# A change to a kernel

A Trainium2 kernel in Tile. Each change is traced through the code before it is run; then its result is given, and at the end why.

## The inputs

The reference program's inputs, by name, type and shape:

~~~text
L0_attn_hidden_states: float32 [8, 256, 256]
L0_attn_Wq: float32 [2048, 256]
L0_attn_Wk: float32 [2048, 256]
L0_attn_Wv: float32 [4096, 256]
L0_attn_Wo: float32 [256, 4096]
L0_attn_Wq_conv: float32 [2048, 128, 4]
L0_attn_bq_conv: float32 [2048]
L0_attn_Wk_conv: float32 [2048, 128, 4]
L0_attn_bk_conv: float32 [2048]
L0_attn_Wg: float32 [16, 256]
L0_attn_bg: float32 [16]
L0_attn_Wb: float32 [16, 256]
L0_attn_bb: float32 [16]
L0_ffn_gate_w: float32 [256, 7]
L0_ffn_expert_bias: float32 [7]
L0_ffn_shared_w1: float32 [1, 256, 256]
L0_ffn_shared_w2: float32 [1, 128, 256]
L0_ffn_routed_w1: float32 [7, 256, 256]
L0_ffn_routed_w2: float32 [7, 128, 256]
L1_attn_w_qkv: float32 [768, 256]
L1_attn_w_swiglu: float32 [2048, 256]
L1_attn_w_out: float32 [256, 1024]
L1_ffn_gate_w: float32 [8, 256]
L1_ffn_w1: float32 [8, 176, 256]
L1_ffn_w2: float32 [8, 176, 256]
L1_ffn_w3: float32 [8, 256, 176]
L1_ffn_sw1: float32 [352, 256]
L1_ffn_sw2: float32 [352, 256]
L1_ffn_sw3: float32 [256, 352]
L2_attn_wq: float32 [256, 256]
L2_attn_bq: float32 [256]
L2_attn_wk: float32 [256, 256]
L2_attn_bk: float32 [256]
L2_attn_wv: float32 [256, 256]
L2_attn_bv: float32 [256]
L2_attn_wo: float32 [256, 256]
L2_attn_bo: float32 [256]
L2_ffn_Wsh_up: float32 [2, 256, 128]
L2_ffn_Wsh_down: float32 [2, 128, 256]
L2_ffn_Wrt_up: float32 [16, 256, 128]
L2_ffn_Wrt_down: float32 [16, 128, 256]
L2_ffn_W_router: float32 [256, 16]
L3_attn_Wq: float32 [16, 256]
L3_attn_Wk: float32 [16, 256]
L3_attn_Wog: float32 [256, 256]
L3_attn_Wig: float32 [256, 256]
L3_attn_g_weight: float32 [256]
L3_ffn_W_router: float32 [8, 256]
L3_ffn_W_sgate: float32 [1, 256]
L3_ffn_Ws_gate_up: float32 [256, 1408]
L3_ffn_Ws_down: float32 [704, 256]
L3_ffn_We_gate_up: float32 [8, 256, 352]
L3_ffn_We_down: float32 [8, 176, 256]
~~~

## The kernel

This version passes the check below. Parts that the changes do not touch are left out, as marked.

~~~python
from contextlib import ExitStack
import numpy as np
import concourse.bass as bass
import concourse.tile as tile
from concourse import mybir
from concourse._compat import with_exitstack
F32 = mybir.dt.float32
I32 = mybir.dt.int32
AF = mybir.ActivationFunctionType
ALU = mybir.AluOpType
AX = mybir.AxisListType
PSUM = bass.MemoryType.PSUM
DRAM = bass.MemoryType.DRAM
P = 128
B, S, D = 8, 256, 256
T = B * S
NT = T // P
NB = T // 512
KD2 = D // P
CAP = T // 7
NEG = -1.0e30
TILES = {e: (2 * T + e * (P - 1)) // P for e in (8, 16)}
def _constants():
    c = {}
    i = np.arange(P)
    eye = np.eye(P, dtype=np.float32)
    c["ident"] = eye
    c["triu"] = (i[:, None] <= i[None, :]).astype(np.float32)
    c["ones"] = np.ones((P, P), np.float32)
    c["maskneg"] = np.where(i[None, :] <= i[:, None], 0.0, NEG).astype(np.float32)
    c["blk"] = ((i[:, None] <= i[None, :]) & (i[:, None] // 32 == i[None, :] // 32)).astype(np.float32)
    z = np.zeros((P, P), np.float32)
    c["dinit"] = np.concatenate([eye, z, eye, eye, z, eye], 1)
    first = (np.arange(2 * S) % 32 == 0).astype(np.float32)
    c["first"] = np.broadcast_to(first, (P, 2 * S))
    c["later"] = np.broadcast_to(1.0 - first, (P, 2 * S))
# ... lines 37 to 43 stand in the diff
        c[f"keep{e}"] = np.broadcast_to(np.tile(np.arange(NT) > 0, e), (P, e * NT))
        c[f"slot{e}"] = np.broadcast_to(np.repeat(np.arange(TILES[e]), e), (P, TILES[e] * e))
    for e in (7, 8, 16):
        c[f"prio{e}"] = np.broadcast_to(np.tile(e - np.arange(e), NT), (P, NT * e))
    at, n = {}, 0
    for k, v in c.items():
        at[k] = (n, n + v.shape[1])
        n += v.shape[1]
    return np.concatenate([np.asarray(v, np.float32) for v in c.values()], 1), at
_CONST, _AT = _constants()
def _kmaj(w):
    return np.ascontiguousarray(w.reshape(KD2, P, -1).transpose(1, 0, 2))
def _up(mats, rows):
    out = np.zeros((P, rows // P, len(mats), KD2, P), np.float32)
    for m, w in enumerate(mats):
        full = np.zeros((D, rows), np.float32)
        full[:, : w.shape[1]] = w
        out[:, :, m] = full.reshape(KD2, P, rows // P, P).transpose(1, 2, 0, 3)
    return out
def _down(w, rows):
    full = np.zeros((rows, D), np.float32)
    full[: w.shape[0]] = w
    return np.ascontiguousarray(full.reshape(rows // P, P, D).transpose(1, 0, 2))
def _experts(mats):
    w = np.concatenate(mats, 2)
    return np.ascontiguousarray(w.reshape(w.shape[0], KD2, P, -1).transpose(2, 0, 1, 3))
def _experts_down(w, n):
    return np.ascontiguousarray(w.reshape(w.shape[0], n, -1, D).transpose(2, 0, 1, 3))
def _cols(w, n):
    return np.ascontiguousarray(w.reshape(n, P).T)
def _layout(i):
    g = {k: np.asarray(v) for k, v in i.items()}
    a = {"x": g["L0_attn_hidden_states"].reshape(T, D), "const": _CONST}
    cat = np.concatenate
    up = cat([g["L0_ffn_routed_w1"], g["L0_ffn_shared_w1"]], 0)
    a["f0_up"] = _up(
        [up[:, :, 128:].transpose(1, 0, 2).reshape(D, 1024), up[:, :, :128].transpose(1, 0, 2).reshape(D, 1024)], 1024
    )
    a["f0_dn"] = _down(cat([g["L0_ffn_routed_w2"], g["L0_ffn_shared_w2"]], 0).reshape(1024, D), 1024)
    a["f0_r"] = _kmaj(g["L0_ffn_gate_w"])
    a["f0_b"] = g["L0_ffn_expert_bias"].reshape(1, 7)
    hk = 16
    for n in "qk":
        a[f"a0_{n}"] = np.ascontiguousarray(g[f"L0_attn_W{n}"].reshape(hk, P, KD2, P).transpose(0, 3, 2, 1))
        a[f"a0_c{n}"] = np.ascontiguousarray(g[f"L0_attn_W{n}_conv"].reshape(hk, P, P, 4).transpose(0, 2, 3, 1))
        a[f"a0_b{n}"] = _cols(g[f"L0_attn_b{n}_conv"], hk)
    a["a0_v"] = np.ascontiguousarray(g["L0_attn_Wv"].reshape(hk, 2, P, D).transpose(0, 2, 1, 3))
    a["a0_o"] = np.ascontiguousarray(g["L0_attn_Wo"].reshape(D, hk, 2, P).transpose(1, 3, 2, 0))
    a["a0_gb"] = _kmaj(cat([g["L0_attn_Wb"], g["L0_attn_Wg"]], 0).T)
    a["a0_bgb"] = cat([g["L0_attn_bb"], g["L0_attn_bg"]]).reshape(32, 1)
    a["f1_eup"] = _experts([g["L1_ffn_w1"].transpose(0, 2, 1), g["L1_ffn_w2"].transpose(0, 2, 1)])
    a["f1_edn"] = _experts_down(g["L1_ffn_w3"].transpose(0, 2, 1), 2)
    a["f1_up"] = _up([g["L1_ffn_sw1"].T, g["L1_ffn_sw2"].T], 384)
    a["f1_dn"] = _down(g["L1_ffn_sw3"].T, 384)
    a["f1_r"] = _kmaj(g["L1_ffn_gate_w"].T)
    a["a1_qkv"] = _kmaj(g["L1_attn_w_qkv"].T)
    sw = g["L1_attn_w_swiglu"]
    a["a1_up"] = _up([sw[1024:].T, sw[:1024].T], 1024)
    a["a1_dn"] = _down(g["L1_attn_w_out"].T, 1024)
# ... lines 103 to 107 left out
    for n in "qkvo":
        a[f"a2_{n}"] = _kmaj(g[f"L2_attn_w{n}"].T)
    for n in "qk":
        a[f"a2_b{n}"] = _cols(g[f"L2_attn_b{n}"], 2)
    for n in "vo":
        a[f"a2_b{n}"] = g[f"L2_attn_b{n}"].reshape(1, D)
# ... lines 114 to 118 left out
    a["f3_r"] = _kmaj(cat([g["L3_ffn_W_router"], g["L3_ffn_W_sgate"]], 0).T)
    for n in "qk":
        w = np.zeros((D, 32), np.float32)
        w[:, :16] = g[f"L3_attn_W{n}"].T
        a[f"a3_{n}"] = _kmaj(w)
    a["a3_og"] = _kmaj(g["L3_attn_Wog"].T)
    a["a3_ig"] = _kmaj(g["L3_attn_Wig"].T)
    a["a3_g"] = g["L3_attn_g_weight"].reshape(1, D)
    return {k: np.ascontiguousarray(v) for k, v in a.items()}
class Net:
    def __init__(self, ctx, tc, io):
        self.tc, self.nc, self.io = tc, tc.nc, io
        nc = self.nc
        self.const = ctx.enter_context(tc.tile_pool(name="const", bufs=1))
        self.flow = ctx.enter_context(tc.tile_pool(name="flow", bufs=1))
        self.small = ctx.enter_context(tc.tile_pool(name="small", bufs=2))
        self.dram = ctx.enter_context(tc.tile_pool(name="dram", bufs=2, space=DRAM))
        self.psum = None
        self.uid = 0
        self.sent = self.dram.tile([max(TILES.values()) * P, D], F32, tag="sent", name="sent", bufs=1)
        self.back = self.dram.tile([max(TILES.values()) * P, D], F32, tag="back", name="back", bufs=1)
        zero = self.const.tile([P, D], F32, tag="zero", name="zero")
        nc.vector.memset(zero, 0.0)
        for s in range(max(TILES.values())):
            nc.gpsimd.dma_start(self.sent[s * P : (s + 1) * P, :], zero)
        self.x = []
        for i in range(NT):
            t = self.flow.tile([P, D], F32, tag=f"x{i}", name=f"x{i}")
            nc.sync.dma_start(t, io["x"][i * P : (i + 1) * P, :])
            self.x.append(t)
        self.c = {}
        for k in ("ident", "prio7", "prio8", "prio16"):
            self.c[k] = self.constant(self.const, k)
    def constant(self, pool, name):
        lo, hi = _AT[name]
        t = pool.tile([P, hi - lo], F32, tag=f"c_{name}", name=f"c_{name}", bufs=1)
        self.nc.sync.dma_start(t, self.io["const"][:, lo:hi])
        return t
    def load(self, pool, name, parts=1):
        src = self.io[name]
        t = pool.tile(list(src.shape), F32, tag=name, name=name, bufs=1)
        n = src.shape[1]
        step = -(-n // parts)
        for lo in range(0, n, step):
            hi = min(n, lo + step)
            self.nc.sync.dma_start(t[:, lo:hi], src[:, lo:hi])
        return t
    def row(self, pool, name):
        src = self.io[name]
        t = pool.tile([P, src.shape[1]], F32, tag=name, name=name, bufs=1)
        self.nc.sync.dma_start(t, src[0, :].partition_broadcast(P))
        return t
    def bank(self, tag, bufs=2):
        return self.psum.tile([P, 512], F32, tag=tag, name=tag, bufs=bufs)
    def rstd(self, out, var, scale, eps):
        nc = self.nc
        nc.vector.tensor_scalar(out, var, scale, eps, ALU.mult, ALU.add)
        nc.scalar.activation(out, out, AF.Sqrt)
        nc.vector.reciprocal(out, out)
    def to_columns(self, tiles, j):
        nc = self.nc
        hT = self.flow.tile([P, KD2, 512], F32, tag=f"hT{j}", name=f"hT{j}")
        for k in range(KD2):
            ps = self.bank("t")
            for q in range(4):
                nc.tensor.transpose(ps[:, q * P : (q + 1) * P], tiles[q][:, k * P : (k + 1) * P], self.c["ident"])
            (nc.vector.tensor_copy if k == 0 else nc.scalar.copy)(hT[:, k, :], ps)
        return hT
    def normed(self, keep=None):
        nc = self.nc
        out = []
        for j in range(NB):
# ... lines 191 to 195 left out
            rs = self.small.tile([P, 4], F32, tag="rs", name="rs")
# ... lines 197 to 213 left out
        ps = self.bank("t")
# ... lines 215 to 261 left out
        for lo in range(0, n * NT, P):
            r = min(P, n * NT - lo)
            ps = self.bank("t")
            nc.tensor.transpose(ps[:r, :P], w[:, lo : lo + r], self.c["ident"])
# ... lines 266 to 270 left out
        d = self.dram.tile([n * NT, P], F32, tag="wt", name="wt")
        for lo, r, t in rows:
            self.nc.sync.dma_start(d[lo : lo + r, :], t[:r, :])
        return d.rearrange("(e i) t -> e (i t)", i=NT)
    def route(self, pool, lg, e, const):
# ... lines 276 to 280 left out
        wt = pool.tile([P, 2, NT], F32, tag="r_wt", name="r_wt", bufs=1)
# ... lines 282 to 297 left out
        total, before = self.bank("t"), self.bank("t")
        nc.tensor.matmul(total[:, : NT * e], lhsT=const["ones"], rhs=flat, start=True, stop=True)
# ... lines 300 to 310 left out
        nc.vector.tensor_tensor_scan(end, const["ones"][:, :e], tiles, 0.0, ALU.mult, ALU.add)
        add = pool.tile([P, e, NT], F32, tag="r_add", name="r_add", bufs=1)
# ... lines 313 to 315 left out
        at = pool.tile([P, e, NT], F32, tag="r_at", name="r_at", bufs=1)
# ... lines 317 to 342 left out
    def experts(self, pool, rows, hT, lg, e, w, n, width, func, const, shared):
        nc, tc = self.nc, self.tc
        slot, wt, which = self.route(pool, lg, e, const)
# ... lines 346 to 365 left out
        got, hs, mids, acts, whiches = {}, {}, {}, {}, {}
# ... lines 367 to 373 left out
        def turn(s):
            ps = self.bank("t")
            for k in range(KD2):
                nc.tensor.transpose(ps[:, k * P : (k + 1) * P], got[s][:, k * P : (k + 1) * P], self.c["ident"])
            t = pool.tile([P, KD2, P], F32, tag="hs", name="hs", bufs=3)
            nc.vector.tensor_copy(t, ps[:, : KD2 * P].rearrange("p (k t) -> p k t", k=KD2))
            hs[s] = t
        def expert_of(s):
            if s % 8 == 0:
                q = min(8, nt - s)
                _, values = nc.values_load_multi_w_load_instructions(
# ... lines 385 to 393 left out
        def first(s):
            x = expert_of(s)
            ps = self.bank("up", 4)
            ncol = up.shape[3]
            for k in range(KD2):
                nc.tensor.matmul(
                    ps[:, :ncol], lhsT=hs[s][:, k, :], rhs=up[:, bass.ds(x, 1), k, :], start=(k == 0), stop=(k == KD2 - 1)
                )
            mid = pool.tile([P, width], F32, tag="emid", name="emid", bufs=3)
            if two:
                act = pool.tile([P, width], F32, tag="eact", name="eact", bufs=3)
                nc.scalar.activation(act, ps[:, :width], func)
                nc.vector.tensor_tensor(mid, act, ps[:, width:ncol], ALU.mult)
            else:
                nc.scalar.activation(mid, ps[:, :width], func)
            mids[s] = mid
# ... lines 410 to 412 left out
                nc.tensor.transpose(ps[:r, c * P : (c + 1) * P], mids[s][:, c * r : (c + 1) * r], self.c["ident"])
# ... lines 414 to 416 left out
        def second(s):
            x = whiches[s]
            y = self.bank("y")
            for c in range(parts):
                nc.tensor.matmul(
                    y[:, :D], lhsT=acts[s][:, c, :], rhs=dn[:, bass.ds(x, 1), c, :], start=(c == 0), stop=(c == parts - 1)
                )
            t = pool.tile([P, D], F32, tag="res", name="res", bufs=4)
            nc.vector.tensor_copy(t, y[:, :D])
            nc.sync.dma_start(back[s * P : (s + 1) * P, :], t)
# ... lines 427 to 449 left out
    def glu(self, pool, hT, up, dn, func, weights=None, scale=1.0):
        for j in range(NB):
            self.glu_block(pool, hT[j], j, up, dn, func, weights, scale)
    def glu_block(self, pool, hT, j, up, dn, func, weights, scale, gate=None):
        nc = self.nc
        nch, nm = up.shape[1], up.shape[2]
# ... lines 456 to 477 left out
        for q in range(4):
# ... lines 479 to 484 left out
            by = scale if gate is None else gate[:, i : i + 1]
            nc.vector.scalar_tensor_tensor(self.x[i], y[:, :D], by, self.x[i], ALU.mult, ALU.add)
def _moe_rows(d, e, width, shared=None):
    def of(c):
        out, lo = [], 0
        while lo < P:
# ... lines 491 to 495 left out
            hi = min(P, (n + 1) * width - c * P)
            out.append((lo, hi, d[n, :]))
            lo = hi
        return out
    return of
def ffn0(net, w, fill=None):
    nc, tc = net.nc, net.tc
    with tc.tile_pool(name="f0", bufs=2, reuse_waits="tile") as pool:
        hT = net.normed()
        E, R = 7, 7 * NT
# ... lines 506 to 511 left out
        sc = net.rows_of(pool, score.rearrange("p e i -> p (e i)"), E)[0][2][:R, :]
# ... lines 513 to 539 left out
        before = pool.tile([R, 1], F32, tag="before_n", name="before_n", bufs=1)
        nc.vector.tensor_copy(before, total(n_equal, "before"))
# ... lines 542 to 546 left out
        wt = pool.tile([R, P], F32, tag="wt_sb", name="wt_sb", bufs=1)
# ... lines 548 to 550 left out
class ValueOut:
    HK = 16
    def __init__(self, net, keep, pool):
        self.net, self.pool = net, pool
        self.vo = keep.tile([P, self.HK, KD2, D], F32, tag="vo", name="vo", bufs=1)
        self.at = 0
        self.ws = {}
# ... lines 558 to 573 left out
        ps = self.net.bank("up", 4)
# ... lines 575 to 586 left out
def attn0(net, vo):
    nc, tc = net.nc, net.tc
    HK = 16
    with tc.tile_pool(name="a0", bufs=2, reuse_waits="tile") as pool:
        hT = net.normed()
# ... lines 592 to 594 left out
        bias = {n: net.load(pool, f"a0_b{n}") for n in "qk"}
# ... lines 596 to 609 left out
        ps = net.bank("t")
        for i in range(NT):
            nc.tensor.transpose(ps[:, i * 32 : (i + 1) * 32], gb[:, i * P : (i + 1) * P], net.c["ident"][:32, :32])
# ... lines 613 to 619 left out
        def scores(cols, decay):
            atts = []
            for b in range(2):
                o = b * 256
                ps = net.bank("t")
                kT, qT = cols["k"], cols["q"]
                nc.tensor.matmul(ps[:, 0:256], lhsT=kT[:, o : o + 128], rhs=qT[:, o : o + 256], start=True, stop=True)
                nc.tensor.matmul(
                    ps[:, 256:384], lhsT=kT[:, o + 128 : o + 256], rhs=qT[:, o + 128 : o + 256], start=True, stop=True
                )
                att = pool.tile([P, 384], F32, tag="att", name="att", bufs=4)
                nc.vector.tensor_tensor(att, ps[:, :384], decay[:, b * 384 : (b + 1) * 384], ALU.mult)
                atts.append(att)
            return atts
# ... lines 634 to 645 left out
        before = None
        for h in range(HK):
            ws = {}
            for n in ("q", "k", "cq", "ck"):
                src = net.io[f"a0_{n}"]
                t = pool.tile(list(src.shape[1:]), F32, tag=f"w{n}", name=f"w{n}")
                nc.sync.dma_start(t, src[h])
                ws[n] = t
            for j in range(NB):
# ... lines 655 to 657 left out
                nc.vector.tensor_tensor_scan(decay, dbc, dinit, 0.0, ALU.mult, ALU.add)
                padded = {}
                for n in "qk":
                    ps = net.bank("up", 4)
                    for k in range(KD2):
                        nc.tensor.matmul(
                            ps, lhsT=ws[n][:, k, :], rhs=hT[j][:, k, :], start=(k == 0), stop=(k == KD2 - 1)
                        )
                    pad = pads[2 * ((h * NB + j) % 2) + (n == "k")]
                    nc.scalar.copy(pad[:, :, 3:259], ps.rearrange("p (b t) -> p b t", b=2))
                    padded[n] = pad
                if before:
                    atts = scores(*before[2:4])
                v = pool.tile([P, 4, 256], F32, tag="v", name="v")
                for half in range(2):
                    ps = net.bank("up", 4)
                    for u in range(2):
                        q = 2 * half + u
                        for k in range(KD2):
                            nc.tensor.matmul(
                                ps[:, u * 256 : (u + 1) * 256],
                                lhsT=hT[j][:, k, q * P : (q + 1) * P],
# ... lines 680 to 683 left out
                    nc.scalar.copy(v[:, 2 * half : 2 * half + 2, :], ps.rearrange("p (u v) -> p u v", u=2))
                if before:
                    outputs(*before[:2], atts, before[4])
                cols = {}
                for n in "qk":
                    pc = net.bank("up", 4)
# ... lines 690 to 697 left out
                    t = pool.tile([P, 512], F32, tag=f"{n}T", name=f"{n}T")
                    nc.scalar.activation(t, pc, AF.Silu, bias=bias[n][:, h : h + 1])
                    cols[n] = t
                before = (h, j, cols, decay, v)
        outputs(*before[:2], scores(*before[2:4]), before[4])
def sparse(net, w, n, e, width, func, gated=False):
    nc = net.nc
    with (
        net.tc.tile_pool(name=n, bufs=2, reuse_waits="tile") as pool,
        net.tc.tile_pool(name=f"{n}k", bufs=1, reuse_waits="tile") as keep,
    ):
        const = {k: net.constant(keep, k) for k in ("ones", "below", "steps", f"keep{e}", f"slot{e}")}
        rows = net.normed(keep)
        hT = [net.to_columns(rows[j], j) for j in range(NB)]
        lg = net.logits(pool, hT, w[f"{n}_r"])
        gate = None
        if gated:
            gate = keep.tile([P, NT], F32, tag="sgate", name="sgate")
            nc.scalar.activation(gate, lg[:, :, e], AF.Sigmoid)
            nc.vector.tensor_scalar(gate, gate, 0.5, None, ALU.mult)
        def shared(j):
            net.glu_block(pool, hT[j], j, w[f"{n}_up"], w[f"{n}_dn"], func, None, 0.5, gate)
        net.experts(pool, [t for r in rows for t in r], hT, lg[:, :, :e], e, w, n, width, func, const, shared)
def ffn1(net, w):
    sparse(net, w, "f1", 8, 176, AF.Silu)
def attn1(net):
    nc, tc = net.nc, net.tc
    EPS = 1.1920929e-07
    with tc.tile_pool(name="a1", bufs=2, reuse_waits="tile") as pool:
        wqkv = net.load(pool, "a1_qkv", parts=2)
        up = net.load(pool, "a1_up", parts=4)
        dn = net.load(pool, "a1_dn", parts=2)
        triu = net.constant(pool, "triu")
        ones = net.constant(pool, "ones")
        with tc.tile_pool(name="a1k", bufs=1, reuse_waits="tile") as keep:
            rows = net.normed(keep)
            qkv, rr = [], []
            for j in range(NB):
                ss = pool.tile([P, 4], F32, tag="ss", name="ss")
                scaled = []
                for q in range(4):
                    h, x = rows[j][q], net.x[4 * j + q]
                    nc.gpsimd.tensor_tensor(x, x, h, ALU.add)
                    junk = pool.tile([P, D], F32, tag="junk", name="junk")
                    nc.scalar.activation(junk, h, AF.Square, accum_out=ss[:, q : q + 1])
                net.rstd(ss, ss, 1.0 / D, EPS)
                for q in range(4):
                    h = pool.tile([P, D], F32, tag="hr", name="hr", bufs=5)
                    nc.vector.tensor_scalar(h, rows[j][q], ss[:, q : q + 1], None, ALU.mult)
                    scaled.append(h)
                hT = net.to_columns(scaled, j)
                r = keep.tile([P, 8], F32, tag=f"r{j}", name=f"r{j}")
                for q in range(4):
                    t = keep.tile([P, 768], F32, tag=f"qkv{4 * j + q}", name=f"qkv{4 * j + q}")
                    for lo, hi in ((0, 512), (512, 768)):
                        ps = net.bank("up", 4)
                        for k in range(KD2):
                            nc.tensor.matmul(
                                ps[:, : hi - lo],
                                lhsT=hT[:, k, q * P : (q + 1) * P],
                                rhs=wqkv[:, k, lo:hi],
                                start=(k == 0),
                                stop=(k == KD2 - 1),
                            )
                        nc.vector.tensor_copy(t[:, lo:hi], ps[:, : hi - lo])
                    for n in range(2):
                        junk = pool.tile([P, D], F32, tag="junk", name="junk")
                        nc.scalar.activation(
                            junk, t[:, n * D : (n + 1) * D], AF.Square, accum_out=r[:, 4 * n + q : 4 * n + q + 1]
                        )
                    qkv.append(t)
                net.rstd(r, r, 1.0 / D, EPS)
                nc.vector.tensor_scalar(r[:, 0:4], r[:, 0:4], -1.0, None, ALU.mult)
                rr.append(r)
            yT = []
            for j in range(NB):
                outs = []
                last = None
                for q in range(4):
                    i = 4 * j + q
                    t, r = qkv[i], rr[j]
                    w = pool.tile([P, 2, D], F32, tag="w", name="w", bufs=3)
                    nc.scalar.activation(w[:, 1, :], t[:, D : 2 * D], AF.Exp, scale=r[:, 4 + q : 5 + q])
                    eq = pool.tile([P, D], F32, tag="eq", name="eq")
                    nc.scalar.activation(eq, t[:, 0:D], AF.Exp, scale=r[:, q : q + 1])
                    nc.gpsimd.tensor_tensor(w[:, 0, :], w[:, 1, :], t[:, 2 * D :], ALU.mult)
                    cum = net.bank("up", 4)
                    wf = w.rearrange("p a d -> p (a d)")
                    if i % 2:
                        nc.tensor.matmul(cum, lhsT=ones, rhs=last, start=True, stop=False)
                    nc.tensor.matmul(cum, lhsT=triu, rhs=wf, start=(i % 2 == 0), stop=True)
                    last = wf
                    nc.vector.tensor_scalar(eq, eq, 1.0, None, ALU.add)
                    nc.vector.scalar_tensor_tensor(eq, cum[:, D:], 1e-6, eq, ALU.add, ALU.mult)
                    nc.vector.reciprocal(eq, eq)
                    y = pool.tile([P, D], F32, tag="yv", name="yv", bufs=5)
                    nc.vector.tensor_tensor(y, cum[:, :D], eq, ALU.mult)
                    outs.append(y)
                yT.append(net.to_columns(outs, j))
        with tc.tile_pool(name="a1g", bufs=2, reuse_waits="tile") as mids:
# ... lines 798 to 932 stand in the diff
    nc, tc = net.nc, net.tc
    CH = 32
    NC = S // CH
    with (
        tc.tile_pool(name="a3", bufs=2, reuse_waits="tile") as pool,
        tc.tile_pool(name="a3k", bufs=1, reuse_waits="tile") as keep,
    ):
        wq, wk = net.load(keep, "a3_q"), net.load(keep, "a3_k")
        wog, wig = net.load(keep, "a3_og"), net.load(keep, "a3_ig")
        gw = net.row(keep, "a3_g")
        blk = net.constant(keep, "blk")
        first, later = net.constant(keep, "first"), net.constant(keep, "later")
        rows = net.normed(keep)
        hT = [net.to_columns(rows[j], j) for j in range(NB)]
        full = [P, 2, S]
        q = keep.tile(full, F32, tag="q", name="q")
        k = keep.tile(full, F32, tag="k", name="k")
        for g in range(2):
            for dst, wt in ((q, wq), (k, wk)):
                ps = net.bank("up", 4)
                for r in range(4):
                    b = 4 * g + r
                    for kk in range(KD2):
                        nc.tensor.matmul(
                            ps[32 * r : 32 * r + 32, :S],
                            lhsT=wt[:, kk, :],
                            rhs=hT[b // 2][:, kk, (b % 2) * S : (b % 2 + 1) * S],
                            start=(kk == 0),
                            stop=(kk == KD2 - 1),
                        )
                nc.scalar.activation(dst[:, g, :], ps[:, :S], AF.Silu if dst is q else AF.Sigmoid)
        flat = "p g t -> p (g t)"
        a = keep.tile(full, F32, tag="a", name="a")
        nc.scalar.activation(a, k, AF.Sigmoid, scale=-1.0)
        a1 = keep.tile(full, F32, tag="a1", name="a1")
        nc.gpsimd.tensor_tensor(a1.rearrange(flat), a.rearrange(flat), first, ALU.mult)
        nc.vector.tensor_tensor(a.rearrange(flat), a.rearrange(flat), later, ALU.mult)
        pr = keep.tile(full, F32, tag="pr", name="pr")
        nc.vector.tensor_tensor_scan(
            pr.rearrange(flat), a.rearrange(flat), a1.rearrange(flat), 0.0, ALU.mult, ALU.add
        )
        nc.vector.scalar_tensor_tensor(q, q, 0.25, pr, ALU.mult, ALU.mult)
        inv = a1
        nc.vector.reciprocal(inv, pr)
        nc.vector.tensor_tensor(k, k, inv, ALU.mult)
        ku = a
        chunks = "p g (c t) -> p (g c) t"
        nc.vector.tensor_tensor(
            ku.rearrange(chunks, t=CH),
            k.rearrange(chunks, t=CH),
            pr.rearrange(chunks, t=CH)[:, :, CH - 1 : CH].to_broadcast([P, 2 * NC, CH]),
# ... lines 984 to 986 left out
        for g in range(2):
            for u in range(2):
                ps = net.bank("t")
                nc.tensor.transpose(ps[:, :P], ku[:, g, u * P : (u + 1) * P], net.c["ident"])
                t = keep.tile([P, P], F32, tag=f"kuT{g}{u}", name=f"kuT{g}{u}")
                nc.vector.tensor_copy(t, ps[:, :P])
                kuT[g, u] = t
        def tile_of(b, u):
            return rows[b // 2][2 * (b % 2) + u]
        state = {}
        zero = keep.tile([P, D], F32, tag="zero", name="zero")
        nc.gpsimd.memset(zero, 0.0)
        for g in range(2):
            state[g, 0] = zero
            for c in range(NC - 1):
                u, rc = c // 4, slice(32 * (c % 4), 32 * (c % 4) + 32)
                ps = net.bank("up", 4)
                for r in range(4):
                    rs = slice(32 * r, 32 * r + 32)
                    nc.tensor.matmul(
                        ps[rs, :D], lhsT=kuT[g, u][rc, rs], rhs=tile_of(4 * g + r, u)[rc, :], start=True, stop=True
                    )
                s = keep.tile([P, D], F32, tag=f"s{g}{c}", name=f"s{g}{c}")
                if c == 0:
                    nc.vector.tensor_copy(s, ps[:, :D])
                else:
                    end = pr[:, g, c * CH + CH - 1 : c * CH + CH]
                    nc.vector.scalar_tensor_tensor(s, state[g, c], end, ps[:, :D], ALU.mult, ALU.add)
                state[g, c + 1] = s
        o = keep.tile([P, NT, D], F32, tag="o", name="o")
        ss = keep.tile([P, NT], F32, tag="ss", name="ss")
        for b in range(B):
            g, r = b // 4, b % 4
            rs = slice(32 * r, 32 * r + 32)
            ps = net.bank("t")
            for u in range(2):
                us = slice(u * P, (u + 1) * P)
                nc.tensor.matmul(ps[:, us], lhsT=k[rs, g, us], rhs=q[rs, g, us], start=True, stop=True)
            att = pool.tile([P, 2, P], F32, tag="att", name="att")
            nc.vector.tensor_tensor(
                att, ps[:, :S].rearrange("p (u t) -> p u t", u=2), blk.unsqueeze(1).to_broadcast([P, 2, P]), ALU.mult
            )
            for u in range(2):
                i = 2 * b + u
                po = net.bank("y")
                nc.tensor.matmul(po[:, :D], lhsT=att[:, u, :], rhs=tile_of(b, u), start=True, stop=False)
                for c in range(4 * u, 4 * u + 4):
                    nc.tensor.matmul(
                        po[32 * (c % 4) : 32 * (c % 4) + 32, :D],
                        lhsT=q[rs, g, c * CH : (c + 1) * CH],
                        rhs=state[g, c][rs, :],
# ... lines 1038 to 1040 left out
                nc.vector.tensor_copy(o[:, i, :], po[:, :D])
                junk = pool.tile([P, D], F32, tag="junk", name="junk")
                nc.scalar.activation(junk, o[:, i, :], AF.Square, accum_out=ss[:, i : i + 1])
        net.rstd(ss, ss, 1.0 / D, 1e-5)
        for i in range(NT):
            tp = net.bank("t")
            for kk in range(KD2):
                nc.tensor.transpose(tp[:, kk * P : (kk + 1) * P], o[:, i, kk * P : (kk + 1) * P], net.c["ident"])
            oT = pool.tile([P, 256], F32, tag="oT", name="oT")
            nc.scalar.copy(oT, tp[:, :256])
            go = net.bank("up", 4)
            for kk in range(KD2):
                nc.tensor.matmul(go[:, :D], lhsT=oT[:, kk * P : (kk + 1) * P], rhs=wog[:, kk, :], start=(kk == 0), stop=False)
            for kk in range(KD2):
                nc.tensor.matmul(
                    go[:, :D],
                    lhsT=hT[i // 4][:, kk, (i % 4) * P : (i % 4 + 1) * P],
# ... lines 1058 to 1066 left out
            nc.gpsimd.tensor_tensor(net.x[i], net.x[i], rm, ALU.add)
FFNS, ATTNS = (ffn0, ffn1, ffn2, ffn3), (attn0, attn1, attn2, attn3)
@with_exitstack
def kernel_body(ctx: ExitStack, tc: tile.TileContext, io, out: bass.AP):
    nc = tc.nc
    net = Net(ctx, tc, io)
    for layer in range(4):
        with tc.tile_pool(name=f"l{layer}", bufs=1, reuse_waits="tile") as pool:
            n = f"f{layer}"
            w = {f"{n}_r": net.load(pool, f"{n}_r")}
            if layer == 0:
                w["f0_b"] = net.row(pool, "f0_b")
# ... lines 1079 to 1085 left out
            with ExitStack() as fused:
                for step in range(3):
                    with tc.tile_pool(name="psum", bufs=2, space=PSUM, reuse_waits="tile") as net.psum:
                        if layer == 0 and step < 2:
                            if step == 0:
                                keep = fused.enter_context(tc.tile_pool(name="a0v", bufs=1, reuse_waits="tile"))
# ... lines 1092 to 1102 left out
def kernel(**inputs):
# ... lines 1104 to 1107 left out
    arrays, io = {}, {}
    for name, a in _layout(inputs).items():
        arrays[f"in_{name}_dram"] = a
        io[name] = nc.dram_tensor(f"in_{name}_dram", a.shape, mybir.dt.from_np(a.dtype), kind="ExternalInput").ap()
# ... lines 1112 to 1116 left out
~~~

## The check

Each version is built for the chip and then run in the instruction-level simulator with its race detector on. The run must end, and the outputs must be finite and agree with the reference within bounds. A version can fail by a data race, a semaphore race, a deadlock, NaN or inf, wrong values, a read of memory that it has not written, or a refusal by the build. The simulator fills memory that was never written with NaN and refuses most reads of bytes that still belong to an earlier tile. Tile gives a tile its slot at its first write; tiles of one tag take their slots in the order in which the code first writes them, while other ready work may be reordered; a deadlock over slots is found when the kernel is built. The race detector takes semaphore waits and drains, with what follows from them, as order. Queue order serves between TensorE's matmuls and transposes, except in the row-tile case below; on another engine it does not order a compute instruction's write after an earlier compute instruction's read, whatever the distance. It also counts as data races, when nothing orders them, two engines on one PSUM bank and 32-partition quadrant, reads included; two matmuls from different row tiles of one tiling mode into one bank and quadrant; and two Pool instructions in which different Q7 cores both read or both write the same 16 partitions, the cores being counted from each operand's start partition. A wait on an engine's compute instruction covers its earlier compute instructions. Most reads of SBUF or PSUM bytes last written under another tensor's name are refused, padding included.

## Change 1, to the kernel above

~~~diff
--- before.py
+++ after.py
@@ -37,7 +37,6 @@
     same = (i[:, None] // NT == i[None, :] // NT).astype(np.float32)
     c["same"] = same
     c["before"] = same * (i[:, None] < i[None, :])
-    c["qmask"] = np.where((i[:, None] // 8) % 4 == np.arange(4)[None, :], 1.0 / np.sqrt(np.float32(8)), 0.0)
     c["below"] = (i[:, None] < i[None, :]).astype(np.float32)
     c["steps"] = np.broadcast_to(128.0 * np.arange(16), (P, 16))
     for e in (8, 16):
@@ -798,135 +797,248 @@
             net.glu(mids, yT, up, dn, AF.Silu)
 def ffn2(net, w):
     sparse(net, w, "f2", 16, P, AF.Gelu)
+class HeadTiles:
+    NH, HD, NC, NA = 32, 8, 4, 12
+    LAG = 7
+    V = HD + 1
+    def __init__(self, net, pool, keep):
+        self.net, self.nc, self.pool = net, net.nc, pool
+        nc = self.nc
+        self.maskneg = net.constant(keep, "maskneg")
+        lo, hi = _AT["ones"]
+        one = net.io["const"][0:8, lo:hi].unsqueeze(1).to_broadcast([8, 2 * self.NC, P])
+        self.sets = []
+        for n in range(2):
+            t = {}
+            for k, shape in (
+                ("qs", [P, self.NC, S]),
+                ("ks", [P, self.NC, S]),
+                ("qm", [P, self.NC, 2, S]),
+                ("km", [P, self.NC, 2, S]),
+            ):
+                t[k] = keep.tile(shape, F32, tag=f"{k}{n}", name=f"{k}{n}")
+                nc.gpsimd.memset(t[k], 0.0)
+            nc.sync.dma_start(t["ks"].rearrange("r c (h t) -> r (c h) t", h=2)[8:P:16], one)
+            self.sets.append(t)
+        self.qd = net.dram.tile([256, T], F32, tag="qd", name="qd", bufs=1)
+        self.kd = net.dram.tile([256, T], F32, tag="kd", name="kd", bufs=1)
+        self.v = []
+        for i in range(NT):
+            t = keep.tile([P, 32 * self.V + 32], F32, tag=f"v{i}", name=f"v{i}")
+            nc.gpsimd.memset(t, 1.0)
+            self.v.append(t)
+        self.p0, self.p1, self.mx, self.o = {}, {}, {}, {}
+    def load(self, b):
+        t = self.sets[b % 2]
+        for src, whole, masked in ((self.qd, "qs", "qm"), (self.kd, "ks", "km")):
+            by = src.rearrange("(c p g r) t -> p g r c t", c=self.NC, p=2, g=4)
+            for p in range(2):
+                for g in range(4):
+                    lo = 32 * g + 16 * p
+                    piece = by[p, g][:, :, b * S : (b + 1) * S]
+                    self.nc.sync.dma_start(t[whole][lo : lo + 8], piece)
+                    self.nc.sync.dma_start(t[masked][lo : lo + 8, :, p, :], piece)
+    def first(self, unit, r):
+        nc = self.nc
+        b, ch = divmod(unit, 2)
+        t = self.sets[b % 2]
+        if r == 0:
+            self.mx[unit] = self.pool.tile([P, 2, 2, 2, 4], F32, tag="mx", name="mx", bufs=3)
+        mx = self.mx[unit]
+        ps = self.net.bank("a", 3)
+        g = r % 4
+        rows = slice(32 * g, 32 * g + 32)
+        if r < 8:
+            n, cc = 2, r // 4
+            c = 2 * ch + cc
+            nc.tensor.matmul(ps, lhsT=t["qs"][rows, c, P:S], rhs=t["km"][rows, c], start=True, stop=True)
+            by = ps.rearrange("q (p k) -> q p k", p=2)
+            diag = by[:, :, P:S]
+            out = mx[:, 1, cc, :, g]
+        else:
+            n = 4
+            for cc in range(2):
+                nc.tensor.matmul(
+                    ps[:, cc * S : (cc + 1) * S],
+                    lhsT=t["qs"][rows, 2 * ch + cc, 0:P],
+                    rhs=t["km"][rows, 2 * ch + cc, :, 0:P],
+                    start=True,
+                    stop=True,
+                )
+            by = ps.rearrange("q (p k) -> q p k", p=4)
+            diag = by
+            out = mx[:, 0, :, :, g].rearrange("q c p -> q (c p)")
+        nc.vector.tensor_tensor(diag, diag, self.maskneg.unsqueeze(1).to_broadcast([P, n, P]), ALU.subtract)
+        nc.vector.tensor_reduce(out, by, AX.X, ALU.min, negate=True)
+    def turn(self, unit):
+        nc = self.nc
+        b, ch = divmod(unit, 2)
+        t = self.sets[b % 2]
+        mx = self.mx.pop(unit).rearrange("q u c p g -> q u (c p g)")
+        ps = self.net.bank("t")
+        for u in range(2):
+            nc.tensor.transpose(ps[:16, u * P : (u + 1) * P], mx[:, u, :], self.net.c["ident"])
+        nm = self.pool.tile([16, S], F32, tag="nm", name="nm", bufs=3)
+        nc.scalar.copy(nm, ps[:16, :S])
+        for cc in range(2):
+            for p in range(2):
+                n = 8 * cc + 4 * p
+                nc.sync.dma_start(t["qm"][16 * p + 8 : P : 32, 2 * ch + cc, p, :], nm[n : n + 4, :])
+    def second(self, unit, r):
+        nc = self.nc
+        b, ch = divmod(unit, 2)
+        t = self.sets[b % 2]
+        ps = self.net.bank("b")
+        g = r % 4
+        rows = slice(32 * g, 32 * g + 32)
+        if r < 4:
+            for cc in range(2):
+                nc.tensor.matmul(
+                    ps[:, cc * S : (cc + 1) * S],
+                    lhsT=t["ks"][rows, 2 * ch + cc, P:S],
+                    rhs=t["qm"][rows, 2 * ch + cc, :, P:S],
+                    start=True,
+                    stop=True,
+                )
+            e = self.pool.tile([P, 4, P], F32, tag="p1", name="p1", bufs=7)
+            nc.scalar.activation(ps, ps, AF.Relu)
+            nc.scalar.activation(e.rearrange("k n q -> k (n q)"), ps, AF.Exp, scale=-1.0)
+            self.causal(e, 4)
+            self.p1[unit, g] = e
+        else:
+            cc = r // 4 - 1
+            c = 2 * ch + cc
+            nc.tensor.matmul(ps, lhsT=t["ks"][rows, c, 0:P], rhs=t["qm"][rows, c], start=True, stop=True)
+            e = self.pool.tile([P, 2, S], F32, tag="p0", name="p0", bufs=9)
+            d = ps.rearrange("k (p q) -> k p q", p=2)[:, :, 0:P]
+            nc.scalar.activation(d, d, AF.Relu)
+            nc.scalar.activation(e.rearrange("k p q -> k (p q)"), ps, AF.Exp, scale=-1.0)
+            d = e[:, :, 0:P]
+            self.causal(d, 2)
+            self.p0[unit, cc, g] = e
+    def causal(self, e, n):
+        self.nc.gpsimd.affine_select(
+            out=e, in_=e, pattern=[[0, n], [1, P]], compare_op=ALU.is_ge, fill=0.0, base=0, channel_multiplier=-1
+        )
+    def values(self, unit, cc):
+        nc = self.nc
+        b, ch = divmod(unit, 2)
+        c = 2 * ch + cc
+        po = self.net.bank("o", 1).rearrange("r (p q) -> r p q", p=2)
+        for p in range(2):
+            for half in range(2):
+                for g in range(4):
+                    h = 8 * c + 4 * p + g
+                    lhsT = self.v[2 * b + half][:, h * self.V : h * self.V + 32]
+                    rows = slice(32 * g, 32 * g + 32)
+                    if half == 0:
+                        nc.tensor.matmul(po[rows, p, :], lhsT=lhsT, rhs=self.p0[unit, cc, g][:, p, :], start=True, stop=False)
+                    else:
+                        nc.tensor.matmul(
+                            po[rows, p, P:S], lhsT=lhsT, rhs=self.p1[unit, g][:, 2 * cc + p, :], start=False, stop=True
+                        )
+        oc = self.pool.tile([P, 2, S], F32, tag="oc", name="oc")
+        nc.scalar.copy(oc, po)
+        return oc
+    def divide(self, unit, cc, oc):
+        nc = self.nc
+        b, ch = divmod(unit, 2)
+        c = 2 * ch + cc
+        ps = self.net.bank("t")
+        for u in range(2):
+            for p in range(2):
+                n = 2 * u + p
+                nc.tensor.transpose(ps[:, n * P : (n + 1) * P], oc[:, p, u * P : (u + 1) * P], self.net.c["ident"])
+        if c == 0:
+            self.o[b] = self.pool.tile([P, 2, self.NC, 64], F32, tag="o", name="o")
+        by = ps.rearrange("q (n d) -> q n d", d=32)
+        rs = self.pool.tile([P, 16], F32, tag="rs2", name="rs2")
+        nc.vector.reciprocal(rs, by[:, :, self.HD])
+        for u in range(2):
+            nc.vector.tensor_tensor(
+                self.o[b][:, u, c, :].rearrange("q (n d) -> q n d", d=self.HD),
+                by[:, 8 * u : 8 * u + 8, 0 : self.HD],
+                rs[:, 8 * u : 8 * u + 8].unsqueeze(2).to_broadcast([P, 8, self.HD]),
+                ALU.mult,
+            )
+    def finish(self, b, wo, bo):
+        nc, net = self.nc, self.net
+        o = self.o.pop(b)
+        tp = net.bank("t")
+        for u in range(2):
+            of = o[:, u].rearrange("q c n -> q (c n)")
+            for k in range(KD2):
+                n = 2 * u + k
+                nc.tensor.transpose(tp[:, n * P : (n + 1) * P], of[:, k * P : (k + 1) * P], net.c["ident"])
+        oT = self.pool.tile([P, 2, KD2, P], F32, tag="oT", name="oT")
+        nc.scalar.copy(oT.rearrange("r u k q -> r (u k q)"), tp)
+        y = net.bank("t").rearrange("q (u d) -> q u d", u=2)
+        for u in range(2):
+            i = 2 * b + u
+            for k in range(KD2):
+                nc.tensor.matmul(y[:, u, :], lhsT=oT[:, u, k, :], rhs=wo[:, k, :], start=(k == 0), stop=(k == 1))
+            nc.gpsimd.tensor_tensor(net.x[i], net.x[i], bo, ALU.add)
+            nc.vector.tensor_tensor(net.x[i], y[:, u, :], net.x[i], ALU.add)
 def attn2(net):
     nc, tc = net.nc, net.tc
-    NH, HD = 32, 8
-    with tc.tile_pool(name="a2", bufs=2, reuse_waits="tile") as pool:
+    with (
+        tc.tile_pool(name="a2", bufs=2, reuse_waits="tile") as pool,
+        tc.tile_pool(name="a2k", bufs=1, reuse_waits="tile") as keep,
+    ):
+        ht = HeadTiles(net, pool, keep)
+        wt = {n: net.load(keep, f"a2_{n}") for n in "qkvo"}
+        bias = {n: net.load(keep, f"a2_b{n}") for n in "qk"}
+        bv, bo = net.row(keep, "a2_bv"), net.row(keep, "a2_bo")
         hT = net.normed()
-        wt = {n: net.load(pool, f"a2_{n}") for n in "qkvo"}
-        bq, bk = net.load(pool, "a2_bq"), net.load(pool, "a2_bk")
-        bv, bo = net.row(pool, "a2_bv"), net.row(pool, "a2_bo")
-        qmask = net.constant(pool, "qmask")
-        maskneg = net.constant(pool, "maskneg")
+        scale = {"q": -1.0 / float(np.sqrt(np.float32(ht.HD))), "k": 1.0}
         for j in range(NB):
-            qx = pool.tile([P, 2, 4, 512], F32, tag="qx", name="qx")
-            kT = pool.tile([P, 2, 512], F32, tag="kT", name="kT")
-            for c in range(2):
-                cs = slice(c * P, (c + 1) * P)
-                ps = net.bank("y")
+            for n, d in (("q", ht.qd), ("k", ht.kd)):
+                for c in range(KD2):
+                    cs = slice(c * P, (c + 1) * P)
+                    ps = net.bank("a" if n == "q" else "b", 3 if n == "q" else 2)
+                    for k in range(KD2):
+                        nc.tensor.matmul(ps, lhsT=wt[n][:, k, cs], rhs=hT[j][:, k, :], start=(k == 0), stop=(k == KD2 - 1))
+                    t = pool.tile([P, 512], F32, tag="qk", name="qk")
+                    nc.vector.tensor_scalar(t, ps, bias[n][:, c : c + 1], scale[n], ALU.add, ALU.mult)
+                    nc.sync.dma_start(d[cs, j * 512 : (j + 1) * 512], t)
+            if j == 0:
+                ht.load(0)
+            for q in range(4):
+                i = 4 * j + q
+                ps = net.bank("t")
                 for k in range(KD2):
                     nc.tensor.matmul(
-                        ps, lhsT=wt["q"][:, k, cs], rhs=hT[j][:, k, :], start=(k == 0), stop=(k == KD2 - 1)
+                        ps[:, :D], lhsT=hT[j][:, k, q * P : (q + 1) * P], rhs=wt["v"][:, k, :], start=(k == 0), stop=(k == KD2 - 1)
                     )
-                for n in range(4):
-                    nc.vector.tensor_scalar(
-                        qx[:, c, n, :], ps, bq[:, c : c + 1], qmask[:, n : n + 1], ALU.add, ALU.mult
-                    )
-                ps = net.bank("y")
-                for k in range(KD2):
-                    nc.tensor.matmul(
-                        ps, lhsT=wt["k"][:, k, cs], rhs=hT[j][:, k, :], start=(k == 0), stop=(k == KD2 - 1)
-                    )
-                nc.scalar.activation(kT[:, c, :], ps, AF.Identity, bias=bk[:, c : c + 1])
-            v = pool.tile([P, 4, D], F32, tag="v", name="v")
-            for q in range(4):
-                ps = net.bank("y")
-                for k in range(KD2):
-                    nc.tensor.matmul(
-                        ps[:, :D],
-                        lhsT=hT[j][:, k, q * P : (q + 1) * P],
-                        rhs=wt["v"][:, k, :],
-                        start=(k == 0),
-                        stop=(k == KD2 - 1),
-                    )
-                nc.vector.tensor_tensor(v[:, q, :], ps[:, :D], bv, ALU.add)
-            def scores(b, u, c, r, sums):
-                t0, ns = b * 256 + u * P, (u + 1) * P
-                g = slice(32 * r, 32 * r + 32)
-                h0 = 16 * c + 4 * r
-                ps = net.psum.tile([P, 4, 256], F32, tag="sc", name="sc", bufs=2)
-                for n in range(4):
-                    nc.tensor.matmul(
-                        ps[:, n, :ns],
-                        lhsT=qx[g, c, n, t0 : t0 + P],
-                        rhs=kT[g, c, b * 256 : b * 256 + ns],
-                        start=True,
-                        stop=True,
-                    )
-                diag = ps[:, :, ns - P : ns]
-                nc.vector.tensor_tensor(diag, diag, maskneg.unsqueeze(1).to_broadcast([P, 4, P]), ALU.add)
-                mx = pool.tile([P, 4], F32, tag="mx", name="mx", bufs=3)
-                nc.vector.tensor_reduce(mx, ps[:, :, :ns], AX.X, ALU.max, negate=True)
-                pt = pool.tile([P, 4, 256], F32, tag="pt", name="pt", bufs=3)
-                for n in range(4):
-                    nc.scalar.activation(
-                        pt[:, n, :ns],
-                        ps[:, n, :ns],
-                        AF.Exp,
-                        bias=mx[:, n : n + 1],
-                        accum_out=sums[:, h0 + n : h0 + n + 1],
-                    )
-                return pt
-            def values(b, u, c, r, pt, po):
-                h0 = 16 * c + 4 * r
-                pT = []
-                for sb in range(u + 1):
-                    tp = net.bank("t")
-                    for n in range(4):
-                        nc.tensor.transpose(
-                            tp[:, n * P : (n + 1) * P], pt[:, n, sb * P : (sb + 1) * P], net.c["ident"]
-                        )
-                    t = pool.tile([P, 512], F32, tag="pT", name="pT", bufs=4)
-                    nc.vector.tensor_copy(t, tp)
-                    pT.append(t)
-                for n in range(4):
-                    hs = slice((h0 + n) * HD, (h0 + n + 1) * HD)
-                    for sb in range(u + 1):
-                        nc.tensor.matmul(
-                            po[:, hs],
-                            lhsT=pT[sb][:, n * P : (n + 1) * P],
-                            rhs=v[:, 2 * b + sb, hs],
-                            start=(sb == 0),
-                            stop=(sb == u),
-                        )
-            def finish(b, u, sums, po):
-                i = 4 * j + 2 * b + u
-                nc.vector.reciprocal(sums, sums)
-                o = pool.tile([P, NH, HD], F32, tag="o", name="o")
+                v = ht.v[i][:, : ht.NH * ht.V].rearrange("t (h d) -> t h d", d=ht.V)[:, :, : ht.HD]
                 nc.vector.tensor_tensor(
-                    o,
-                    po[:, :D].rearrange("p (h d) -> p h d", d=HD),
-                    sums.unsqueeze(2).to_broadcast([P, NH, HD]),
-                    ALU.mult,
+                    v,
+                    ps[:, :D].rearrange("t (h d) -> t h d", d=ht.HD),
+                    bv.rearrange("t (h d) -> t h d", d=ht.HD),
+                    ALU.add,
                 )
-                of = o.rearrange("p h d -> p (h d)")
-                tp = net.bank("t")
-                for k in range(KD2):
-                    nc.tensor.transpose(tp[:, k * P : (k + 1) * P], of[:, k * P : (k + 1) * P], net.c["ident"])
-                oT = pool.tile([P, 256], F32, tag="oT", name="oT")
-                nc.scalar.copy(oT, tp[:, :256])
-                y = net.bank("y")
-                for k in range(KD2):
-                    nc.tensor.matmul(
-                        y[:, :D], lhsT=oT[:, k * P : (k + 1) * P], rhs=wt["o"][:, k, :], start=(k == 0), stop=(k == 1)
-                    )
-                nc.gpsimd.tensor_tensor(net.x[i], net.x[i], bo, ALU.add)
-                nc.vector.tensor_tensor(net.x[i], y[:, :D], net.x[i], ALU.add)
-            before = None
-            for b in range(2):
-                for u in range(2):
-                    sums = pool.tile([P, NH], F32, tag="sums", name="sums")
-                    po = net.bank("y")
-                    for c in range(2):
-                        for r in range(4):
-                            pt = scores(b, u, c, r, sums)
-                            if before:
-                                values(*before[0])
-                                if before[1]:
-                                    finish(*before[1])
-                            before = (b, u, c, r, pt, po), (b, u, sums, po) if c == 1 and r == 3 else None
-            values(*before[0])
-            finish(*before[1])
+        na, units = ht.NA, 2 * B
+        due = []
+        for t in range(units * na + na + ht.LAG + 8):
+            if t < units * na:
+                if t % (2 * na) == 2 * na - 3 and t // (2 * na) + 1 < B:
+                    ht.load(t // (2 * na) + 1)
+                ht.first(*divmod(t, na))
+            if t % na == 2 and 0 < t // na <= units:
+                ht.turn(t // na - 1)
+            for at, what in [x for x in due if x[0] == t]:
+                what()
+            s = t - na - ht.LAG
+            if 0 <= s < units * na:
+                unit, r = divmod(s, na)
+                ht.second(unit, r)
+                if r in (7, 11):
+                    def later(unit=unit, cc=r // 4 - 1, t=t):
+                        oc = ht.values(unit, cc)
+                        due.append((t + 4, lambda: ht.divide(unit, cc, oc)))
+                        if unit % 2 and cc:
+                            due.append((t + 6, lambda: ht.finish(unit // 2, wt["o"], bo)))
+                    due.append((t + 3, later))
 def ffn3(net, w):
     sparse(net, w, "f3", 8, 176, AF.Silu, gated=True)
 def attn3(net):
~~~

### Trace

1. The diff, in order.
   - `_constants` drops `qmask`; offsets in `_AT` are recomputed.
   - New class `HeadTiles`: `__init__` makes two sets of `qs`, `ks`, `qm`, `km`, DRAM tiles `qd`, `kd`, and 16 `v{i}` tiles.
   - `load` fills a set from DRAM. `first` makes negated scores and row maxima in PSUM tag `a`. `turn` moves the maxima into `qm`. `second` makes key-major probabilities in tag `b`. `values` uses tag `o`; `divide` and `finish` use tag `t`.
   - `attn2` is rewritten: projections, DRAM stores, then one pipelined loop over `t` with a `due` list.

2. Constants. `qmask` was read only by the removed lines of `attn2`. `ones` and `maskneg` remain, and `_AT["ones"]` is a 128-column range. Closes.

3. PSUM count. Tags: `a` 3, `b` 2, `o` 1, and `t` 2, from `bank` and its default. That is 8 banks of 2 KiB, which is all there is. `normed` shows only `t`; `to_columns` uses `t`. The old `attn2` also filled eight: `y` 2, `t` 2, `sc` 2 × 2. It fits.

4. Head layout. `"(c p g r) t -> p g r c t"` gives row 64c+32p+8g+r, so h = 8c+4p+g with r the head dimension. Destination is `lo = 32 * g + 16 * p`, 8 partitions, `[8, 4, 256]` on both sides. For g=3, p=1, lo=112, ending at 120. `km[lo:lo+8, :, p, :]` is nonzero only in its own p slot, so `qs[rows, c, P:S]` against `km[rows, c]` yields two heads in 512 columns without mixing. Partitions 8 to 15 of each 16 are zero in `qs` and `km` by memset.

5. Is every partition read by the matmuls written? All four tiles get `nc.gpsimd.memset(t[k], 0.0)` over 128 partitions. `ks` gets ones at `[8:P:16]`, which is 8, 24, ..., 120: eight rows, against a source of `[8, 8, 128]`. `load` writes only `lo:lo+8`, so row 8 survives reloads. The memset and DMA share bytes of one tile, and Tile orders them.

6. Sign and maximum. `scale["q"]` is -1/√8, so `ps` holds -s. Subtracting `maskneg` adds 1e30 to masked entries. `ALU.min` with `negate=True` gives max s = m. In `second`, row 8 contributes 1·m, so `ps` = m - s; Relu then Exp with scale -1 gives exp(s - m). Could a masked key overflow? There m - s may be negative, but Relu clamps it and `affine_select` zeroes it (keep where q - k >= 0). The Relu covers all of the r<4 block, and the `0:P` diagonal otherwise. Unmasked blocks have m >= s up to rounding.

7. Index of the maxima. `mx` is (u, c, p, g). r=0..7 writes u=1, shape `[P, 2]`; r=8..11 writes u=0, `(c p)` with step 4 throughout, four values matching `by` of p=4. `turn` transposes `[128, 16]`, row n=8cc+4p+g. The DMA sends `nm[n:n+4]` to partitions 16p+8, +32, +64, +96. Four rows to four; 256 columns u·128+q. Agrees.

8. Row tiles and banks. `first` uses a 32-row operand in row group g, one bank per r. Both r>=8 matmuls use one row group. The next row group in that bank must pass the slot release, after the DVE reduce. In `values`, K is 128 with four column quadrants, so there is one row tile. DVE accesses to `y[:, 0, :]` while PE writes `y[:, 1, :]` share a bank, but Tile serialises engines within a bank of a tensor.

9. Do accumulation bits clash in `values`? The Trainium skill's PSUM page says a starting matmul clears the bits of its bank and quadrant, not the data. For each quadrant the order is p=0 half 0 start, p=0 half 1 adding, then p=1 start. The p=0 group is complete before the clear, and its data stays. Columns `P:S` at half 1 find bits set by half 0. Closes.

10. Values slices. h=31: 279 to 311 of 320 columns; the tail is 1.0 by memset. Column 8 of each head stays 1.0 because the vector write stops at `ht.HD`, so output row 32g+8 is the sum. All 32 rows and 512 columns of `po` are written. In `divide`, column group 8u+4p+g, element 8 is the sum; the output lands at 64c+8(4p+g)+d = 8h+d. Correct for `wo`.

11. Schedule. Unit 0: `first` at t=0..11, `turn` at 14, `second` from t=19. The qm maxima precede `second`. `load(b+1)` at t=24b+21: the last `second` of batch b-1 is unit 2b-1, r=11, at 24b-12+11+19 = 24b+18, earlier in code; `first` of the new batch is at 24b+24. Last trip: s=191 at t=210, values 213, divide 214, finish 216; the range ends at 192+12+7+8=219. `later` binds its own `t`, so the appended times lie ahead of 213. All run.

12. Slots. `p1` with 7: unit n has 4; the next unit writes r=0, 1 before its predecessor's cc=1 values run at r=2, ahead of `second`. Six live. `p0` with 9: r=4..9 before the cc=0 values at r=10, so six. `mx` 3: two live. `o` 2: batch b finishes at the next batch's r=5, while the next `divide` with c=0 comes at its r=11. No cycle. `oc` 2 and PSUM `o` 1 are read within the following step.

13. Legality. DVE operations take at most one PSUM input: mask, reciprocal, multiply and final add each pair PSUM with SBUF or nothing. GpSimd touches only SBUF, all from partition 0, so its cores keep to their own partitions. ScalarE writes fp32 to PSUM in place; Tile orders Relu before Exp. DMA with a partition step in dim 0 is what the DMA page allows.

14. Space. `a2k`: 48 KiB of sets, 20 of `v`, 8 of weights, 2.5 of rows and mask. `a2`: 4+14+18+3+4+4+4 plus small, near 52. With `flow` 32 and constants 3.5, near 166 KiB. The layer's loads are partly in left-out lines; expert weights near 32 KiB bring it near 200 of about 208. The total cannot be formed, and printed lines show no overflow.

15. Weighing. No printed line leaves an unwritten read, an unordered pair or a wrong index. The riskiest new access is the reload of a `qm`/`ks` set, closed by t=24b+21 after 24b+18 together with Tile's tracked dependencies. The remaining doubt is SBUF space. The forecast is a pass.

Verdict before the run: it passes the check (chance of passing: 77 in 100).

### Result

The version passed the check. It also gave the right result on a Trainium2 chip.

## Why change 1 passed

A near version produced NaN or inf:

~~~text
NonfiniteError: dt.float32@b_13981_set:[[512, 128], [1, 512]]_acted has 1 nonfinite elements, 0.00152587890625%
~~~

From that version to this one:

~~~diff
--- before.py
+++ after.py
@@ -869,6 +869,6 @@
             diag = by
             out = mx[:, 0, :, :, g].rearrange("q c p -> q (c p)")
-        nc.vector.tensor_tensor(diag, diag, self.maskneg.unsqueeze(1).to_broadcast([P, n, P]), ALU.add)
-        nc.vector.tensor_reduce(out, by, AX.X, ALU.max, negate=True)
+        nc.vector.tensor_tensor(diag, diag, self.maskneg.unsqueeze(1).to_broadcast([P, n, P]), ALU.subtract)
+        nc.vector.tensor_reduce(out, by, AX.X, ALU.min, negate=True)
     def turn(self, unit):
         nc = self.nc
@@ -902,5 +902,6 @@
                 )
             e = self.pool.tile([P, 4, P], F32, tag="p1", name="p1", bufs=7)
-            nc.scalar.activation(e.rearrange("k n q -> k (n q)"), ps, AF.Exp)
+            nc.scalar.activation(ps, ps, AF.Relu)
+            nc.scalar.activation(e.rearrange("k n q -> k (n q)"), ps, AF.Exp, scale=-1.0)
             self.causal(e, 4)
             self.p1[unit, g] = e
@@ -910,5 +911,7 @@
             nc.tensor.matmul(ps, lhsT=t["ks"][rows, c, 0:P], rhs=t["qm"][rows, c], start=True, stop=True)
             e = self.pool.tile([P, 2, S], F32, tag="p0", name="p0", bufs=9)
-            nc.scalar.activation(e.rearrange("k p q -> k (p q)"), ps, AF.Exp)
+            d = ps.rearrange("k (p q) -> k p q", p=2)[:, :, 0:P]
+            nc.scalar.activation(d, d, AF.Relu)
+            nc.scalar.activation(e.rearrange("k p q -> k (p q)"), ps, AF.Exp, scale=-1.0)
             d = e[:, :, 0:P]
             self.causal(d, 2)
@@ -988,5 +991,5 @@
         bv, bo = net.row(keep, "a2_bv"), net.row(keep, "a2_bo")
         hT = net.normed()
-        scale = {"q": 1.0 / float(np.sqrt(np.float32(ht.HD))), "k": 1.0}
+        scale = {"q": -1.0 / float(np.sqrt(np.float32(ht.HD))), "k": 1.0}
         for j in range(NB):
             for n, d in (("q", ht.qd), ("k", ht.kd)):
~~~

The place most easily broken is the Exp over masked keys. In `second`, scores are formed key-major and the causal mask comes only afterwards, in `self.causal`. The maximum m from `first` covers allowed keys only, so a masked key can have s far above m.

The near version kept q positive and ran `AF.Exp` straight on s - m. A masked entry exceeding about 88 overflows fp32, before `affine_select` could replace it by 0. Its message fits: `[[512, 128], [1, 512]]` is the size of a `p0` or `p1` tile, and 0.00152587890625% is one element of 65536. The message names no instruction, but `b_13981` carries the name that `self.net.bank("b")` gives the bank in `second`, and `_acted` fits an activation. In the near version the only printed activation on a bank of that tag is the Exp of `second`, so its result is the place.

The passing version negates q through `scale`, subtracts `maskneg`, and takes `ALU.min` with `negate=True`, so `ps` holds m - s. `nc.scalar.activation(ps, ps, AF.Relu)`, or `activation(d, d, AF.Relu)` on the `0:P` diagonal, raises negative values to 0, and `scale=-1.0` then gives at most 1. Unclamped columns hold only allowed keys, where m is at least s up to rounding. Allowed entries keep their value. The rule that decides is the code's arithmetic together with the check's refusal of inf on the way.

The trace in hindsight. The forecast was right. Step 6 decided it: it asks whether a masked key could overflow and closes it with the Relu before Exp, which is what the near version lacked. Step 15 names the set reload as riskiest; the near run shows the exponent was the tighter spot, though step 6 had closed it.

The recount agrees: 8 banks; 24b+18 before 24b+21; s=191 at t=210, finish at 216 below 219; six live in `p1` and `p0`.

Step 3 on `normed` and step 14's layer weights rested on left-out lines. The build and run settle the open doubt on SBUF space, and the chip run confirms the result.

To carry over. When a change applies a causal mask after the exponential, check that every masked score is bounded before Exp, since a maximum taken over allowed keys does not bound it.
